# Rescheduling the attention layer's message pipeline: loads issued one step earlier, message matmuls and table adds one step later, PE and Vector work reordered within a step

A Trainium2 kernel in raw Bass, reviewed for correctness before it was run.

## The reference

~~~python
import numpy as np
import jax
import jax.numpy as jnp
def _softmax(x, axis=-1):
    return jax.nn.softmax(x, axis=axis)
def _gelu(x):
    return jax.nn.gelu(x, approximate=True)
def _silu(x):
    return jax.nn.silu(x)
def _sigmoid(x):
    return jax.nn.sigmoid(x)
def _layernorm(x, axis=-1, eps=1e-05):
    m = jnp.mean(x, axis=axis, keepdims=True)
    v = jnp.var(x, axis=axis, keepdims=True)
    return (x - m) / jnp.sqrt(v + eps)
def _scatter_add(tgt, idx, src, axis=0):
    return tgt.at[idx].add(src)
def _segment_sum(src, seg, n):
    return jax.ops.segment_sum(src, seg, n)
kernel_name = 'mk_gnn_resnorm_d2_gnn_r8_275127'
def setup_inputs(seed: int=0):
    np.random.seed(seed)
    _w = jnp.asarray
    def _rec_inputs():
        import jax
        import jax.numpy as jnp
        _gk = jax.random.key(seed)
        x = -0.0005121 + 1.001 * jax.random.normal(jax.random.fold_in(_gk, 1), (12500, 32), jnp.float32)
        src = jax.random.randint(jax.random.fold_in(_gk, 2), (200000,), 0, 12500, jnp.int32)
        dst = jnp.minimum((12500 * jax.random.uniform(jax.random.fold_in(_gk, 3), (200000,)) ** 2.0).astype(jnp.int32), 99999)
        _o = jnp.argsort(dst, stable=True)
        src = src[_o]
        dst = dst[_o]
        edge_attr3_2x32 = -8.16379e-05 + 0.999858 * jax.random.normal(jax.random.fold_in(_gk, 12), (200000, 2, 32), jnp.float32)
        return (x, src, dst, edge_attr3_2x32)
    x, src, dst, edge_attr3_2x32 = _rec_inputs()
    def _L0_gnn_setup():
        import jax, jax.numpy as jnp
        import numpy as np
        N_NODES = 12500
        N_EDGES = 200000
        D_IN, D_HID, D_OUT = (32, 64, 32)
        def sage_conv(x, edge_index, W_l, b_l, W_r, num_segments):
            src, dst = (edge_index[0], edge_index[1])
            agg = jax.ops.segment_sum(x[src], dst, num_segments=num_segments)
            return agg @ W_l.T + b_l + x @ W_r.T
        key = jax.random.key(seed)
        ks = jax.random.split(key, 8)
        x = jax.random.normal(ks[0], (N_NODES, D_IN), dtype=jnp.float32)
        edge_index = jax.random.randint(ks[1], (2, N_EDGES), 0, N_NODES, dtype=jnp.int64)
        s_in = 1.0 / np.sqrt(D_IN)
        s_hid = 1.0 / np.sqrt(D_HID)
        W_l_in = jax.random.normal(ks[2], (D_HID, D_IN), dtype=jnp.float32) * s_in
        b_l_in = jnp.zeros((D_HID,), dtype=jnp.float32)
        W_r_in = jax.random.normal(ks[3], (D_HID, D_IN), dtype=jnp.float32) * s_in
        W_l_out = jax.random.normal(ks[4], (D_OUT, D_HID), dtype=jnp.float32) * s_hid
        b_l_out = jnp.zeros((D_OUT,), dtype=jnp.float32)
        W_r_out = jax.random.normal(ks[5], (D_OUT, D_HID), dtype=jnp.float32) * s_hid
        return {'x': x, 'edge_index': edge_index, 'W_l_in': W_l_in, 'b_l_in': b_l_in, 'W_r_in': W_r_in, 'W_l_out': W_l_out, 'b_l_out': b_l_out, 'W_r_out': W_r_out}
    _L0_gnn_all = _L0_gnn_setup()
    _L0_gnn_in = {k: v for k, v in _L0_gnn_all.items() if k in ('W_l_in', 'b_l_in', 'W_r_in', 'W_l_out', 'b_l_out', 'W_r_out')}
    del _L0_gnn_all
    def _L1_gnn_setup():
        import jax, jax.numpy as jnp
        import numpy as np
        N = 6250
        E = 200000
        H = 2
        F = 32
        IN = 32
        OUT = 32
        NEG_SLOPE = 0.2
        key = jax.random.key(seed)
        ks = jax.random.split(key, 11)
        s = 0.1
        return {'feat': jax.random.normal(ks[0], (N, IN), jnp.float32), 'r_feat': jax.random.normal(ks[1], (E, H, F), jnp.float32), 'src': jax.random.randint(ks[2], (E,), 0, N), 'dst': jax.random.randint(ks[3], (E,), 0, N), 'W1': jax.random.normal(ks[4], (IN, OUT), jnp.float32) * s, 'b1': jnp.zeros((OUT,), jnp.float32), 'W2s': jax.random.normal(ks[5], (IN, H * F), jnp.float32) * s, 'b2s': jnp.zeros((H * F,), jnp.float32), 'W2d': jax.random.normal(ks[6], (IN, H * F), jnp.float32) * s, 'b2d': jnp.zeros((H * F,), jnp.float32), 'attn': jax.random.normal(ks[7], (1, H, F), jnp.float32) * s}
    _L1_gnn_all = _L1_gnn_setup()
    _L1_gnn_in = {k: v for k, v in _L1_gnn_all.items() if k in ('W1', 'b1', 'W2s', 'b2s', 'W2d', 'b2d', 'attn')}
    del _L1_gnn_all
    return {'x': x, 'src': src, 'dst': dst, 'edge_attr3_2x32': edge_attr3_2x32, 'L0_gnn_W_l_in': _L0_gnn_in['W_l_in'], 'L0_gnn_b_l_in': _L0_gnn_in['b_l_in'], 'L0_gnn_W_r_in': _L0_gnn_in['W_r_in'], 'L0_gnn_W_l_out': _L0_gnn_in['W_l_out'], 'L0_gnn_b_l_out': _L0_gnn_in['b_l_out'], 'L0_gnn_W_r_out': _L0_gnn_in['W_r_out'], 'L1_gnn_W1': _L1_gnn_in['W1'], 'L1_gnn_b1': _L1_gnn_in['b1'], 'L1_gnn_W2s': _L1_gnn_in['W2s'], 'L1_gnn_b2s': _L1_gnn_in['b2s'], 'L1_gnn_W2d': _L1_gnn_in['W2d'], 'L1_gnn_b2d': _L1_gnn_in['b2d'], 'L1_gnn_attn': _L1_gnn_in['attn']}
def reference(x, src, dst, edge_attr3_2x32, L0_gnn_W_l_in, L0_gnn_b_l_in, L0_gnn_W_r_in, L0_gnn_W_l_out, L0_gnn_b_l_out, L0_gnn_W_r_out, L1_gnn_W1, L1_gnn_b1, L1_gnn_W2s, L1_gnn_b2s, L1_gnn_W2d, L1_gnn_b2d, L1_gnn_attn):
    import jax
    import jax.numpy as jnp
    def _L0_gnn_ref(x, edge_index, W_l_in, b_l_in, W_r_in, W_l_out, b_l_out, W_r_out):
        import jax, jax.numpy as jnp
        import numpy as np
        N_NODES = 12500
        N_EDGES = 200000
        D_IN, D_HID, D_OUT = (32, 64, 32)
        def sage_conv(x, edge_index, W_l, b_l, W_r, num_segments):
            src, dst = (edge_index[0], edge_index[1])
            agg = jax.ops.segment_sum(x[src], dst, num_segments=num_segments)
            return agg @ W_l.T + b_l + x @ W_r.T
        n = x.shape[0]
        h = sage_conv(x, edge_index, W_l_in, b_l_in, W_r_in, n)
        h = jax.nn.relu(h)
        out = sage_conv(h, edge_index, W_l_out, b_l_out, W_r_out, n)
        return out
    def _L1_gnn_ref(feat, r_feat, src, dst, W1, b1, W2s, b2s, W2d, b2d, attn):
        import jax, jax.numpy as jnp
        import numpy as np
        N = 6250
        E = 200000
        H = 2
        F = 32
        IN = 32
        OUT = 32
        NEG_SLOPE = 0.2
        n = feat.shape[0]
        feat_src = (feat @ W2s + b2s).reshape(n, H, F)
        feat_dst = (feat @ W2d + b2d).reshape(n, H, F)
        en = feat_src[src]
        ev = feat_dst[dst]
        e = jax.nn.leaky_relu(en + ev, negative_slope=NEG_SLOPE)
        e = jnp.sum(e * attn, axis=-1, keepdims=True)
        m = jax.ops.segment_max(e, dst, num_segments=n)
        m = jnp.where(jnp.isfinite(m), m, 0.0)
        ee = jnp.exp(e - m[dst])
        denom = jax.ops.segment_sum(ee, dst, num_segments=n)
        alpha = ee / jnp.maximum(denom[dst], 1e-09)
        msg = jax.nn.softmax(en * r_feat * alpha, axis=-1)
        g_agg = jax.ops.segment_sum(msg, dst, num_segments=n)
        g_sum = jnp.sum(g_agg, axis=1)
        rst = (feat + g_sum) @ W1 + b1
        return rst
    edge_index = jnp.stack([src, dst])
    x = _layernorm(x + _L0_gnn_ref(x, edge_index, L0_gnn_W_l_in, L0_gnn_b_l_in, L0_gnn_W_r_in, L0_gnn_W_l_out, L0_gnn_b_l_out, L0_gnn_W_r_out), axis=-1)
    x = _layernorm(x + _L1_gnn_ref(x, edge_attr3_2x32, src, dst, L1_gnn_W1, L1_gnn_b1, L1_gnn_W2s, L1_gnn_b2s, L1_gnn_W2d, L1_gnn_b2d, L1_gnn_attn), axis=-1)
    return x
_drawn_inputs = setup_inputs
def setup_inputs(seed=0):
    import zlib
    import numpy as np
    out = dict(_drawn_inputs(seed))
    spreads = {'L0_gnn_b_l_in': (0.0, 0.296),
     'L0_gnn_b_l_out': (0.0, 0.8),
     'L1_gnn_b1': (0.0, 0.1),
     'L1_gnn_b2s': (0.0, 0.8),
     'L1_gnn_b2d': (0.0, 0.8)}
    factors = {'edge_attr3_2x32': 8.0, 'L1_gnn_W2s': 8.0, 'L1_gnn_W2d': 8.0, 'L1_gnn_attn': 8.0}
    for name, (base, spread) in spreads.items():
        noise = np.random.default_rng([zlib.crc32(name.encode()), seed]).standard_normal(out[name].shape)
        drawn = base * np.exp(spread * noise) if base else spread * noise
        out[name] = jnp.asarray(drawn.astype(out[name].dtype))
    for name, factor in factors.items():
        out[name] = (out[name] * factor).astype(out[name].dtype)
    return out
~~~

## The kernel before

This version passed the check below.

Parts that the change does not touch are left out, as marked.

~~~python
import concourse.bass as bass
from concourse import mybir
from concourse.alu_op_type import AluOpType as ALU
from contextlib import ExitStack
F32 = mybir.dt.float32
I32 = mybir.dt.int32
ACT = mybir.ActivationFunctionType
AX = mybir.AxisListType
DVE_ENGINE = [mybir.EngineType.DVE]
SP_ENGINE = [mybir.EngineType.SP]
P = 128
HEAD = 4
K = 4
GROUP = P * K
WINDOW = 128
SLOTS = 4
SG = 2
ST = SG * K
IG = SLOTS * SG
F = 32
HID = 64
H = 2
ROW = HID + H
PART = 7
BEFORE = 3
SROWS = 64
BIG = 1.0e38
EPS = 1e-5
SLOPE = 0.2
CLAMPED = "set-up clamps the starts"
NOWHERE = 1 << 20
def sizes(n_nodes, n_edges):
# ... lines 33 to 36 left out
    return iters, groups, rows, chunks
def iterations(engine, count, body):
    body(0, True)
    with engine.Fori(1, count) as it:
        body(it, False)
class Link:
    def __init__(self, engine, sem):
        self.engine, self.sem, self.count, self.base = engine, sem, 0, 0
    def __call__(self, instruction):
        instruction.then_inc(self.sem, 1)
        self.count += 1
        self.engine.wait_ge(self.sem, self.base + self.count)
    def iteration(self, i, per_iteration, before):
        self.base, self.count = i * per_iteration + before, 0
    def after(self, total):
        self.base, self.count = 0, total
def wide(ap, at, shape):
    return ap.unsqueeze(at).to_broadcast(shape)
def build(nc, x, src, dst, edge_attr, wl_in, bl_in, wr_in, wl_out, bl_out, wr_out,
          w1, b1, w2s, b2s, w2d, b2d, attn, out):
    N, E = x.shape[0], src.shape[0]
    IT, G, J, NCH = sizes(N, E)
    LONG = K * GROUP
    NK = NCH * K
    FULLJ, RESTJ = E // LONG, E % LONG
    assert J <= P and RESTJ % K == 0 and N % K == 0
    y_dram = nc.dram_tensor("y_scratch", (NCH * GROUP, F), F32, kind="Internal").ap()
    fs_dram = nc.dram_tensor("fs_scratch", (NCH * GROUP, ROW), F32, kind="Internal").ap()
    fd_dram = nc.dram_tensor("fd_scratch", (NCH * GROUP, ROW), F32, kind="Internal").ap()
    en_dram = nc.dram_tensor("en_scratch", (IT * SLOTS, P, ST * ROW), F32, kind="Internal").ap()
    dst_dram = nc.dram_tensor("dst_scratch", ((BEFORE + G + SROWS + 1) * GROUP,), I32, kind="Internal").ap()
    dcol_dram = nc.dram_tensor("dst_columns", (P, G * K), F32, kind="Internal").ap()
    drow_dram = nc.dram_tensor("dst_rows", (J, LONG), F32, kind="Internal").ap()
    e_dram = nc.dram_tensor("scores_scratch", (G * GROUP, H), F32, kind="Internal").ap()
    nd_dram = nc.dram_tensor("stats_scratch", (NCH * GROUP, 2 * H), F32, kind="Internal").ap()
    def skewed(engine, chunks, lags, step, unroll=2, peel=0):
        loops = (chunks - HEAD - peel) // unroll
        for c in range(HEAD):
# ... lines 75 to 78 left out
        for c in range(HEAD + unroll * loops, chunks + lags):
            step(c, c % unroll, c, c)
    def inside(chunks, lo, hi, lag):
        return lo - lag >= 0 and hi - lag < chunks
    with ExitStack() as whole:
        def sb(name, shape, dt=F32, ctx=whole):
            return ctx.enter_context(nc.sbuf_tensor(name, shape, dt))
        by_slot = {stage: [whole.enter_context(nc.semaphore(f"{stage}_gathered{s}")) for s in range(SLOTS)]
                   for stage in ("sum_x", "sum_y", "scores")}
        alone = {stage: whole.enter_context(nc.semaphore(f"{stage}_gathered"))
                 for stage in ("all_x", "all_y", "scores", "messages")}
        spent = []
        def new_sem(ctx, name):
            sem = ctx.enter_context(nc.semaphore(name))
# ... lines 93 to 125 left out
        with ExitStack() as ctx:
# ... lines 127 to 147 left out
            ps_t = ctx.enter_context(nc.psum_tensor("ps_t", [P, 16, P], F32))
            ps_w = ctx.enter_context(nc.psum_tensor("ps_w", [P, 4, P], F32))
            ps_b = ctx.enter_context(nc.psum_tensor("ps_b", [P, 512], F32))
# ... lines 151 to 170 left out
            def _(pool):
                pool.iota(iota_i[:, :], [[1, P]], base=0, channel_multiplier=0).then_inc(iotas, 1)
                pool.iota(pid_i[:, :], [[0, 1]], base=0, channel_multiplier=1).then_inc(iotas, 1)
                pool.memset(nodes[:, N // GROUP:NCH, :, :], 0.0).then_inc(pads_set, 1)
                pool.memset(w_node[:, :], 0.0).then_inc(pads_set, 1)
# ... lines 176 to 330 left out
        def segment_sum_pass(tag, table_dram, table):
            with ExitStack() as ctx:
                ps = [ctx.enter_context(nc.psum_tensor(f"{tag}_ps{i}", [F, SG, WINDOW], F32)) for i in range(2)]
# ... lines 334 to 341 left out
                def _(act):
                    def iteration(it, first):
                        for s in range(SLOTS):
                            if not first:
# ... lines 346 to 351 left out
                def _(pool):
                    def iteration(it, first):
                        for s in range(SLOTS):
                            pool.wait_ge(idx_staged[s], it + 1)
                            if not first:
                                pool.wait_ge(summed[s], it)
                            pool.sem_inc(opened, 1)
                            for t in range(ST):
# ... lines 360 to 365 left out
                def _(pe):
                    def iteration(it, first):
                        for s in range(SLOTS):
                            par = s % 2
                            pe.wait_ge(onehot_ready, it * SLOTS + s + 1)
                            pe.wait_ge(gathered[s], it * (16 * ST) + 16 * ST)
                            if s >= 2 or not first:
                                pe.wait_ge(added[par], it * IG // 2 + s // 2 * SG)
                            for g in range(SG):
                                for k in range(K):
                                    m = pe.matmul(ps[par][:, g, :], gath[:, s, g * K + k, 0:F],
                                                  onehot[:, par, g * K + k, :], start=(k == 0), stop=(k == K - 1))
                            m.then_inc(summed[s], 1)
                    iterations(pe, IT, iteration)
                @block.vector
                def _(dve):
# ... lines 382 to 386 left out
                    make_onehot(0, 0)
                    def iteration(it, first):
                        _, starts = nc.values_load_multi_w_load_instructions(
                            win[0:1, bass.ds(it * IG, IG)], engines=DVE_ENGINE, min_val=0, max_val=N,
                            skip_runtime_bounds_check_because=CLAMPED)
                        for s in range(SLOTS):
                            par = s % 2
                            if s or not first:
                                dve.wait_ge(summed[(s - 1) % SLOTS], it + (1 if s else 0))
                            make_onehot(1 - par, it * IG + (s + 1) * SG)
                            dve.wait_ge(summed[s], it + 1)
                            for g in range(SG):
                                if g or s:
                                    prev_par = par if g else 1 - par
                                    prev = s // 2 * SG + g if g else (s - 1) // 2 * SG + SG
                                    dve.wait_ge(added[prev_par], it * (IG // 2) + prev)
                                else:
                                    if not first:
                                        dve.wait_ge(added[1], it * (IG // 2))
                                at = table[0:F, bass.ds(starts[s * SG + g], WINDOW)]
                                dve.tensor_tensor(at, at, ps[par][:, g, :], ALU.add).then_inc(added[par], 1)
                    iterations(dve, IT, iteration)
        NS = IT * SLOTS
        general_e = e_tab[:, BEFORE:BEFORE + G, :, :]
        NB = NK
        SLOT = SG * GROUP
        nc_general = {"min_val": 0, "max_val": 1}
        def only_if_general(engine):
            return engine.If(engine.value_load(general[0:1, 0:1], **nc_general) != 0)
        def done(engine, instruction, sem, count):
            instruction.then_inc(sem, 1)
            engine.wait_ge(sem, count)
        def general_sum(tag, rows, table, slots, fill):
            with ExitStack() as ctx:
                rel = sb(f"{tag}_rel", [P, ST], F32, ctx)
                ps = ctx.enter_context(nc.psum_tensor(f"{tag}_ps", [rows, WINDOW], F32))
# ... lines 423 to 426 left out
                block = ctx.enter_context(nc.Block())
                def over(engine, body):
                    with only_if_general(engine):
                        with engine.Fori(0, slots // SLOT) as n:
# ... lines 431 to 452 left out
                def _(pe):
                    def body(n, left):
                        pe.wait_ge(programs["filled"], (n + 1) * programs["signals"])
                        pe.sem_inc(begun, 1)
                        with pe.Fori(0, NB) as b:
                            pe.wait_ge(onehot_ready, n * NB + b + 1)
                            for t in range(ST):
                                m = pe.matmul(ps[:, :], gath[:, 0, t, 0:rows], onehot[:, 0, t, :],
                                              start=(t == 0), stop=(t == ST - 1))
                            m.then_inc(summed, 1)
                    over(pe, body)
                @block.vector
                def _(dve):
                    with only_if_general(dve):
                        done(dve, dve.memset(table[0:rows, :], 0.0), zeroed, 1)
                    def body(n, left):
# ... lines 469 to 471 left out
                        with dve.Fori(0, NB) as b:
                            step = n * NB + b + 1
                            dve.tensor_tensor(onehot[:, 0, :, :], wide(iota[:, :], 1, [P, ST, WINDOW]),
                                              wide(rel[:, :], 2, [P, ST, WINDOW]), ALU.is_equal)\
                               .then_inc(onehot_ready, 1)
                            dve.wait_ge(summed, step)
                            at = table[0:rows, bass.ds(b * WINDOW, WINDOW)]
                            done(dve, dve.tensor_tensor(at, at, ps[:, :], ALU.add), added, step)
# ... lines 480 to 553 left out
        def general_softmax():
            with ExitStack() as ctx:
# ... lines 556 to 592 left out
                def _(pool):
                    with only_if_general(pool):
                        pool.iota(idx_buf[:, 0, 0:1], [[0, 1]], base=0, channel_multiplier=1).then_inc(number_in, 1)
                @block.vector
                def _(dve):
                    link = Link(dve, link_sem)
                    with only_if_general(dve):
# ... lines 600 to 603 left out
                        for which, s in enumerate(passes):
                            with dve.Fori(0, J) as q:
                                dve.tensor_copy(number[:, :], first[:, :]).then_inc(s["asked"], 1)
                                dve.wait_ge(s["asked"], q + 1)
                                dve.wait_ge(s["rows_in"], q * 32 + 32)
# ... lines 609 to 630 left out
        def messages():
            gathered = alone["messages"]
            def fill(ctx, asked):
# ... lines 634 to 667 left out
                def on_vector(dve, n):
# ... lines 669 to 681 left out
                    link(dve.tensor_tensor(exps[:, :, :], scores, tops, ALU.subtract))
                    dve.tensor_scalar(exps[:, :, :], exps[:, :, :], 0.0, None, ALU.min).then_inc(less, 1)
                    link(dve.tensor_tensor(en, en, r, ALU.mult))
                    link(dve.tensor_reduce(weight[:, :, :], heads(en), AX.X, ALU.max))
                    link(dve.tensor_tensor(heads(en), heads(en), over(weight[:, :, :]), ALU.subtract))
                    dve.wait_ge(exp_done, n + 1)
                    link(dve.tensor_tensor(weight[:, :, :], exps[:, :, :], recips, ALU.mult))
                    dve.tensor_tensor(heads(en), heads(en), over(weight[:, :, :]), ALU.mult).then_inc(centred, 1)
                    dve.wait_ge(msg_exp, n + 1)
                    link(dve.tensor_reduce(weight[:, :, :], heads(en), AX.X, ALU.add))
                    link(dve.reciprocal(weight[:, :, :], weight[:, :, :]))
                    dve.tensor_tensor(heads(en), heads(en), over(weight[:, :, :]), ALU.mult).then_inc(filled, 1)
                return {"vector": on_vector, "gpsimd": on_gpsimd, "sync": on_sync, "scalar": on_scalar,
                        "filled": filled, "signals": 1}
# ... lines 696 to 698 left out
        with ExitStack() as ctx:
# ... lines 700 to 703 left out
            ps_x = [ctx.enter_context(nc.psum_tensor(f"ps_x{i}", [F, K, P], F32)) for i in range(2)]
            ps_h = [ctx.enter_context(nc.psum_tensor(f"ps_h{i}", [P, K, P], F32)) for i in range(2)]
            ps_y = [ctx.enter_context(nc.psum_tensor(f"ps_y{i}", [P, K, HID], F32)) for i in range(2)]
# ... lines 707 to 785 left out
        def layer_norm(dve, act_sqrt, sqrt_done, link, v, work, mean, var, result):
# ... lines 787 to 790 left out
            link(dve.tensor_reduce(var[:, :], work, AX.X, ALU.add))
            dve.tensor_scalar(var[:, :], var[:, :], 1.0 / F, EPS, ALU.mult, ALU.add).then_inc(act_sqrt, 1)
            dve.wait_ge(sqrt_done, 1)
            link(dve.reciprocal(var[:, :], var[:, :]))
            link(dve.tensor_tensor(result, v, wide(var[:, :], 2, [P, NK, F]), ALU.mult))
        with ExitStack() as ctx:
# ... lines 797 to 810 left out
            with ExitStack() as part:
                ps = part.enter_context(nc.psum_tensor("ps_agg", [P, NK, F], F32))
# ... lines 813 to 839 left out
            ps_x = [ctx.enter_context(nc.psum_tensor(f"ps_x1{i}", [F, K, P], F32)) for i in range(2)]
            ps_f = [ctx.enter_context(nc.psum_tensor(f"ps_f{i}", [P, K, 256], F32)) for i in range(2)]
            block = ctx.enter_context(nc.Block())
            WN = 2 * ROW + F
# ... lines 844 to 880 left out
            def _(dve):
                def step(c, par, lo, hi):
# ... lines 883 to 887 left out
                    if inside(NCH, lo, hi, 1):
                        dve.wait_ge(f_copied, c)
                        dve.tensor_tensor(rest[:, bass.ds(c - 1, 1), :, :].rearrange("p c k f -> p (c k) f"),
                                          nodes[:, bass.ds(c - 1, 1), :, :].rearrange("p c k f -> p (c k) f"),
                                          ps_f[1 - par][:, :, 2 * ROW:WN], ALU.add).then_inc(r_copied, 1)
                skewed(dve, NCH, 1, step)
            @block.sync
# ... lines 895 to 904 left out
        LAG = (PART + 1) * SLOTS + 1
        NS = IT * SLOTS
        assert PART * IG + BEFORE <= SROWS and IT > PART + 3
        with ExitStack() as ctx:
# ... lines 909 to 942 left out
            FIRST, LAST, SAME, JOIN, NEXT, BOTH, BOTHN, NBOTH, NBOTHN, NJOIN, NNEXT, VALUE, STATE = range(13)
            saved = sb("saved", [1, 2, H], F32, ctx)
            cin = sb("cin", [1, P], F32, ctx)
            ps_o = [ctx.enter_context(nc.psum_tensor(f"ps_o{i}", [WINDOW, K, P], F32)) for i in range(2)]
            ps_e = [ctx.enter_context(nc.psum_tensor(f"ps_e{i}", [P, K, P], F32)) for i in range(2)]
            ps_m = [ctx.enter_context(nc.psum_tensor(f"ps_m{i}", [HID, 512], F32)) for i in range(2)]
            ps_s = ctx.enter_context(nc.psum_tensor("ps_s", [P, K, P], F32))
            ps_r = ctx.enter_context(nc.psum_tensor("ps_r", [P, 512], F32))
# ... lines 951 to 961 left out
                exped, a_ready, a_turned, a_copied, s_set, e_staged = map(sem, (
                    "dst_in", "masks_made", "s_link", "e_turned", "ends_ready", "ends_turned", "cin_ready",
                    "cin_turned", "shifted", "exped", "a_ready", "a_turned", "a_copied", "s_set", "e_staged"))
            loaded = [sem(f"loaded{s}") for s in range(SLOTS)]
            (multiplied, top_ready, bias_ready, exp_done, sum_ready, rec_ready, msg_ready, oh_msg_ready, summed,
             added) = map(sem, ("multiplied", "top_ready", "bias_ready", "exp_done", "sum_ready", "rec_ready",
                                "msg_ready", "oh_msg_ready", "summed", "added"))
            block = ctx.enter_context(nc.Block())
            r_view = edge_attr.rearrange("e h f -> e (h f)")
            def is_static(it):
                return it % PART == 0 or -SLOTS < it * SLOTS - LAG < SLOTS
            def walk(engine, before, step, softmax):
                it = 0
                while it < IT:
                    if is_static(it):
                        before(it)
                        for s in range(SLOTS):
                            if it and it % PART == 0:
                                softmax(it // PART - 1, s)
                            m = it * SLOTS + s
                            step(m, m - LAG if m >= LAG else None, s)
                        it += 1
                        continue
                    end = it
                    while end < IT and not is_static(end):
                        end += 1
                    with engine.Fori(it, end) as i:
                        before(i, it * SLOTS >= LAG)
                        for s in range(SLOTS):
                            m = i * SLOTS + s
                            step(m, m - LAG if it * SLOTS >= LAG else None, s)
                    it = end
                for piece in range(SLOTS):
                    softmax((IT - 1) // PART, piece)
                n = NS - LAG
                loops = (NS - SLOTS - n) // SLOTS
                with engine.Fori(0, loops) as i:
                    before(("tail", i * SLOTS + n))
                    for u in range(SLOTS):
                        step(None, i * SLOTS + (n + u), (n + u) % SLOTS)
                for n in range(n + loops * SLOTS, NS + 2):
                    before(("tail", n))
                    step(None, n, n % SLOTS)
            def exists(n, lag):
                return n is not None and (not isinstance(n, int) or 0 <= n - lag < NS)
            def after(n, least):
                return not isinstance(n, int) or n >= least
            def slot_count(m, s, per):
                if isinstance(m, int):
                    return (m // SLOTS + 1) * per
                return (m - s) * (per // SLOTS) + per
            @block.sync
            def _(sp):
                starts = []
                def load_dst(part):
                    first = part * PART * IG * GROUP
                    for h in range(H):
                        rows = slice(h * SROWS, (h + 1) * SROWS)
                        sp.dma_start(dst_i[rows, 0:GROUP], dst_dram[first:first + SROWS * GROUP]
                                     .rearrange("(j q) -> j q", q=GROUP)).then_inc(dst_in, 16)
                        sp.dma_start(dst_i[rows, GROUP:GROUP + 1],
                                     dst_dram[first + GROUP:first + SROWS * GROUP + 1:GROUP]
                                     .rearrange("(j a) -> j a", a=1), allow_slow_non_contiguous=True)\
                          .then_inc(dst_in, 16)
                def before(it, messages=True):
                    if not isinstance(it, tuple):
                        starts[:] = nc.values_load_multi_w_load_instructions(
                            win[0:1, bass.ds(it * IG, IG)], engines=SP_ENGINE, min_val=0, max_val=N,
                            skip_runtime_bounds_check_because=CLAMPED)[1]
                def step(m, n, s):
                    if m is not None:
                        if after(m, SLOTS):
                            sp.wait_ge(spread[SG - 1], m - (SLOTS - 1))
                        for g in range(SG):
                            sp.dma_start(fdw[:, s, g, :], fd_dram[bass.ds(starts[s * SG + g], WINDOW), :])\
                              .then_inc(fd_loaded[s], 16)
                    if exists(n, 0):
                        q = s if m is None else (s - LAG) % SLOTS
                        if after(n, SLOTS):
                            sp.wait_ge(summed, n - (SLOTS - 1))
                        sp.wait_ge(en_stored[q], slot_count(n, q, 16))
                        sp.dma_start(en[:, q, :, :].rearrange("p t f -> p (t f)"),
                                     en_dram[bass.ds(n, 1), :, :].rearrange("a p f -> (a p) f"))\
                          .then_inc(loaded[q], 16)
                        for g in range(SG):
                            parts = P
                            if isinstance(n, int):
                                parts = min(P, max(0, E - (n * SG + g) * GROUP) // K)
                            if parts:
                                sp.dma_start(r[0:parts, q, g * K:(g + 1) * K, :].rearrange("p t f -> p (t f)"),
                                             r_view[bass.ds((n * SG + g) * GROUP, parts * K), :]
                                             .rearrange("(p k) f -> p (k f)", k=K)).then_inc(loaded[q], 16)
                    if m is not None:
                        sp.wait_ge(gathered[s], slot_count(m, s, 16 * ST))
                        sp.dma_start(en_dram[bass.ds(m, 1), :, :].rearrange("a p f -> (a p) f"),
                                     gath[:, s, :, :].rearrange("p t f -> p (t f)")).then_inc(en_stored[s], 16)
                def softmax(part, piece):
                    if piece == 0:
                        sp.wait_ge(masks_made, part + 1)
                        if (part + 1) * PART < IT:
                            load_dst(part + 1)
                    if piece == 3 and (part + 1) * PART >= IT:
                        for s in range(SLOTS):
                            sp.wait_ge(en_stored[s], IT * 16)
                sp.wait_ge(s_set, 1)
                load_dst(0)
                walk(sp, before, step, softmax)
            @block.gpsimd
            def _(pool):
                def iteration(it, first):
                    for s in range(SLOTS):
                        pool.wait_ge(idx_staged[s], it + 1)
                        if not first:
                            pool.wait_ge(spread[SG - 1], it * SLOTS + (s - SLOTS + 1))
                            pool.wait_ge(en_stored[s], it * 16)
                        pool.sem_inc(opened, 1)
# ... lines 1078 to 1084 left out
            def _(pe):
                def turn(m, par):
                    pe.wait_ge(onehot_ready, m + 1)
                    for g in range(SG):
                        if after(m, 1):
                            pe.wait_ge(copied[g], m)
                        for k in range(K):
                            t = pe.transpose(ps_o[g][:, k, :], onehot[:, par, g * K + k, :], ident[:, :])
                        t.then_inc(turned[g], 1)
                def step(m, n, s):
                    if m is not None:
                        turn(m + 1, (s + 1) % 2)
                        pe.wait_ge(fd_loaded[s], slot_count(m, s, 16 * SG))
                        pe.wait_ge(gathered[s], slot_count(m, s, 16 * ST))
                        for g in range(SG):
                            pe.wait_ge(copied[g], m + 1)
                            if after(m, 1):
                                pe.wait_ge(spread_used[g], m)
                            for k in range(K):
                                pe.matmul(ps_e[g][:, k, 0:ROW], oht[:, s % 2, g * K + k, :], fdw[:, s, g, :],
                                          start=True, stop=False)
                                t = pe.matmul(ps_e[g][:, k, 0:ROW], ident[:, :], gath[:, s, g * K + k, :],
                                              start=False, stop=True)
                            t.then_inc(spread[g], 1)
                    if exists(n, 1):
                        q = (s - 1 - (0 if m is None else LAG)) % SLOTS
                        par = q % 2
                        pe.wait_ge(msg_ready, n)
                        pe.wait_ge(oh_msg_ready, n)
                        if after(n, 3):
                            pe.wait_ge(added, (n - 2) * SG)
                        for g in range(SG):
                            for k in range(K):
                                t = pe.matmul(ps_m[par][:, g * WINDOW:(g + 1) * WINDOW],
                                              en[:, q, g * K + k, 0:HID], oh_msg[:, par, g * K + k, :],
                                              start=(k == 0), stop=(k == K - 1))
                        t.then_inc(summed, 1)
                def softmax(part, piece):
                    def out_and_back(n):
                        pe.wait_ge(ends_ready, part * 5 + 2 + n)
# ... lines 1125 to 1151 left out
            def _(act):
                AHEAD = SLOTS - 1
# ... lines 1154 to 1165 left out
                def step(m, n, s):
# ... lines 1167 to 1169 left out
                    if exists(n, 0):
                        q = s if m is None else (s - LAG) % SLOTS
                        act.wait_ge(bias_ready, n + 1)
                        for i in range(ST * H):
                            rows = en[:, q, i // H, i % H * F:(i % H + 1) * F]
                            e = act.activation(rows, rows, ACT.Exp, bias=bias[:, q, i:i + 1],
                                               scale=weight[:, q, i:i + 1])
                        e.then_inc(exp_done, 1)
                def softmax(part, piece):
                    if piece == 2:
                        act.wait_ge(shifted, part + 1)
# ... lines 1181 to 1186 left out
            def _(dve):
                link = Link(dve, s_link)
                starts, base = [], [0]
                def make_onehot(to, group, ready):
                    dve.tensor_tensor(
                        to, wide(iota[:, :], 1, [P, ST, WINDOW]),
                        wide(dst_rel[:, bass.ds(group, SG), :].rearrange("p g k -> p (g k)"), 2, [P, ST, WINDOW]),
                        ALU.is_equal).then_inc(ready, 1)
                def before(it, messages=True):
                    if not messages:
                        return
                    if isinstance(it, tuple):
                        n = it[1]
                    else:
                        n = it * SLOTS - LAG
                    if isinstance(n, int):
                        if n + SLOTS - 1 < 2:
                            return
                        n = min(max(n - 2, 0), NS - SLOTS)
                        base[0] = n * SG
                        first = n * SG
                    else:
                        base[0] = None
                        first = (n - 2) * SG
                    starts[:] = nc.values_load_multi_w_load_instructions(
                        win[0:1, bass.ds(first, IG)], engines=DVE_ENGINE, min_val=0, max_val=N,
                        skip_runtime_bounds_check_because=CLAMPED)[1]
                def step(m, n, s):
                    q = s if m is None else (s - LAG) % SLOTS
                    q1 = (q - 1) % SLOTS
                    if exists(n, 0):
                        dve.wait_ge(loaded[q], arrived(n, q))
                        feats = en[:, q, :, 0:HID]
                        dve.tensor_tensor(feats, feats, r[:, q, :, :], ALU.mult).then_inc(multiplied, 1)
                    if m is not None:
                        if after(m, 1):
                            dve.wait_ge(turned[SG - 1], m)
                        make_onehot(onehot[:, (s + 1) % 2, :, :], (m + 1) * SG, onehot_ready)
                    if exists(n, 0):
                        dve.wait_ge(multiplied, n + 1)
                        dve.tensor_reduce(top[:, :], en[:, q, :, 0:HID].rearrange("p t (h f) -> p t h f", h=H), AX.X,
                                          ALU.max).then_inc(top_ready, 1)
                        dve.tensor_copy(weight[:, q, :],
                                        a_tab[:, bass.ds(n * SG, SG), :, :].rearrange("p g k h -> p (g k h)"))
                    if m is not None:
                        for g in range(SG):
                            dve.wait_ge(spread[g], m + 1)
                            dve.scalar_tensor_tensor(lrelu[:, g * K:(g + 1) * K, :], ps_e[g][:, :, 0:HID], 0.0,
                                                     wide(attn_sb[:, :], 1, [P, K, HID]), ALU.max, ALU.mult)\
                               .then_inc(masked, 1)
                            dve.tensor_copy(lin[:, g * K:(g + 1) * K, :], ps_e[g][:, :, HID:ROW])\
                               .then_inc(spread_used[g], 1)
                    if exists(n, 0):
                        dve.wait_ge(top_ready, n + 1)
                        dve.scalar_tensor_tensor(bias[:, q, :], top[:, :], -1.0,
                                                 a_tab[:, bass.ds(n * SG, SG), :, :].rearrange("p g k h -> p (g k h)"),
                                                 ALU.mult, ALU.mult).then_inc(bias_ready, 1)
                    if m is not None:
                        dve.wait_ge(masked, (m + 1) * SG)
                        to = e_tab[:, bass.ds(m * SG + BEFORE, SG), :, :].rearrange("p g k h -> p (g k h)")
                        dve.tensor_reduce(to, lrelu.rearrange("p t (h f) -> p (t h) f", h=H), AX.X, ALU.add)\
                           .then_inc(reduced, 1)
                    if exists(n, 1):
                        if after(n, 3):
                            dve.wait_ge(summed, n - 2)
                        make_onehot(oh_msg[:, q1 % 2, :, :], (n - 1) * SG, oh_msg_ready)
                    if m is not None:
                        dve.wait_ge(reduced, m + 1)
                        dve.wait_ge(spread_used[SG - 1], m + 1)
                        to = e_tab[:, bass.ds(m * SG + BEFORE, SG), :, :].rearrange("p g k h -> p (g k h)")
                        dve.tensor_tensor(to, to, lin[:, :, :].rearrange("p t h -> p (t h)"), ALU.add).then_inc(scored, 1)
                    if exists(n, 1):
                        dve.wait_ge(exp_done, n)
                        dve.tensor_reduce(total[:, q1, :], en[:, q1, :, 0:HID].rearrange("p t (h f) -> p t h f", h=H),
                                          AX.X, ALU.add).then_inc(sum_ready, 1)
                    if exists(n, 2):
                        dve.wait_ge(summed, n - 1)
                        for g in range(SG):
                            if after(n, 3) or g:
                                dve.wait_ge(added, (n - 2) * SG + g)
                            j = (n - 2) * SG + g - base[0] if isinstance(n, int) else (
                                s * SG + g if m is not None else (s - (NS - LAG)) % SLOTS * SG + g)
                            to = table_a[0:HID, bass.ds(starts[j], WINDOW)]
                            dve.tensor_tensor(to, to, ps_m[q % 2][:, g * WINDOW:(g + 1) * WINDOW], ALU.add)\
                               .then_inc(added, 1)
                    if exists(n, 1):
                        dve.wait_ge(sum_ready, n)
                        dve.reciprocal(total[:, q1, :], total[:, q1, :]).then_inc(rec_ready, 1)
                        dve.wait_ge(rec_ready, n)
                        feats = en[:, q1, :, 0:HID].rearrange("p t (h f) -> p t h f", h=H)
                        dve.tensor_tensor(feats, feats,
                                          wide(total[:, q1, :].rearrange("p (t h) -> p t h", h=H), 3, [P, ST, H, F]),
                                          ALU.mult).then_inc(msg_ready, 1)
                def arrived(n, q):
                    if not isinstance(n, int):
                        return slot_count(n, q, 16 * (1 + SG))
                    count = 0
                    for i in range(q, n + 1, SLOTS):
# ... lines 1285 to 1313 left out
                def totals(part, n, is_max):
# ... lines 1315 to 1327 left out
                    link(dve.tensor_tensor_scan(back[:, ::-1], gates[:, 1:GROUP + 1][:, ::-1], f_row[:, ::-1],
                                                ends[:, 3:4], op0, op1))
                def softmax(part, piece):
                    if piece == 0:
                        dve.wait_ge(scored, min(IT, (part + 1) * PART) * SLOTS)
                        first = part * PART * IG
                        dve.tensor_copy(f_row.rearrange("p (k h g) -> p k h g", k=K, h=H),
# ... lines 1335 to 1366 left out
                    if piece == 3:
                        link(dve.tensor_scalar(back, back, 1e-9, None, ALU.max))
                        link(dve.reciprocal(back, back))
                        link(dve.tensor_tensor(e_row, e_row, back, ALU.mult))
                        dve.tensor_scalar(e_row, e_row, 2.0, None, ALU.min).then_inc(a_ready, 1)
                        dve.wait_ge(a_turned, part + 1)
                        lo = part * PART * IG - (SG if part else 0)
# ... lines 1374 to 1389 left out
        with ExitStack() as ctx:
# ... lines 1391 to 1394 left out
            ps = ctx.enter_context(nc.psum_tensor("ps_out", [P, NK, F], F32))
# ... lines 1396 to 1427 left out
_INS = ["x", "src", "dst", "edge_attr3_2x32", "L0_gnn_W_l_in", "L0_gnn_b_l_in", "L0_gnn_W_r_in", "L0_gnn_W_l_out",
        "L0_gnn_b_l_out", "L0_gnn_W_r_out", "L1_gnn_W1", "L1_gnn_b1", "L1_gnn_W2s", "L1_gnn_b2s", "L1_gnn_W2d",
        "L1_gnn_b2d", "L1_gnn_attn"]
def kernel(**inputs):
# ... lines 1432 to 1436 left out
    for name in _INS:
        a = np.ascontiguousarray(inputs[name])
        arrays[f"in_{name}"] = a
        args.append(nc.dram_tensor(f"in_{name}", a.shape, mybir.dt.from_np(a.dtype), kind="ExternalInput").ap())
    out = nc.dram_tensor("out", arrays["in_x"].shape, F32, kind="ExternalOutput").ap()
# ... lines 1442 to 1444 left out
~~~

## The change

The attention pass walks the edge slots once, with score work on slot m and message work on slot n = m - LAG. The change gives some cross-engine hand-offs more time. The sync engine fetches `en` and the edge features one step ahead, PE multiplies message n-2 instead of n-1, and Vector adds message n-3 instead of n-2. Within a step, PE runs the score matmuls before the next one-hot transposes, and Vector produces the exp bias before it waits for the scores. `walk` takes its lag as a parameter, and its tail gains one step to drain the longer pipeline.

~~~diff
--- before.py
+++ after.py
@@ -967,40 +967,40 @@
              added) = map(sem, ("multiplied", "top_ready", "bias_ready", "exp_done", "sum_ready", "rec_ready",
                                 "msg_ready", "oh_msg_ready", "summed", "added"))
             block = ctx.enter_context(nc.Block())
             r_view = edge_attr.rearrange("e h f -> e (h f)")
-            def is_static(it):
-                return it % PART == 0 or -SLOTS < it * SLOTS - LAG < SLOTS
-            def walk(engine, before, step, softmax):
+            def walk(engine, before, step, softmax, lag=LAG):
+                def is_static(it):
+                    return it % PART == 0 or -SLOTS < it * SLOTS - lag < SLOTS
                 it = 0
                 while it < IT:
                     if is_static(it):
                         before(it)
                         for s in range(SLOTS):
                             if it and it % PART == 0:
                                 softmax(it // PART - 1, s)
                             m = it * SLOTS + s
-                            step(m, m - LAG if m >= LAG else None, s)
+                            step(m, m - lag if m >= lag else None, s)
                         it += 1
                         continue
                     end = it
                     while end < IT and not is_static(end):
                         end += 1
                     with engine.Fori(it, end) as i:
-                        before(i, it * SLOTS >= LAG)
+                        before(i, it * SLOTS >= lag)
                         for s in range(SLOTS):
                             m = i * SLOTS + s
-                            step(m, m - LAG if it * SLOTS >= LAG else None, s)
+                            step(m, m - lag if it * SLOTS >= lag else None, s)
                     it = end
                 for piece in range(SLOTS):
                     softmax((IT - 1) // PART, piece)
-                n = NS - LAG
+                n = NS - lag
                 loops = (NS - SLOTS - n) // SLOTS
                 with engine.Fori(0, loops) as i:
                     before(("tail", i * SLOTS + n))
                     for u in range(SLOTS):
                         step(None, i * SLOTS + (n + u), (n + u) % SLOTS)
-                for n in range(n + loops * SLOTS, NS + 2):
+                for n in range(n + loops * SLOTS, NS + 3):
                     before(("tail", n))
                     step(None, n, n % SLOTS)
             def exists(n, lag):
                 return n is not None and (not isinstance(n, int) or 0 <= n - lag < NS)
@@ -1011,8 +1011,9 @@
                     return (m // SLOTS + 1) * per
                 return (m - s) * (per // SLOTS) + per
             @block.sync
             def _(sp):
+                AHEAD = LAG - 1
                 starts = []
                 def load_dst(part):
                     first = part * PART * IG * GROUP
                     for h in range(H):
@@ -1035,9 +1036,9 @@
                         for g in range(SG):
                             sp.dma_start(fdw[:, s, g, :], fd_dram[bass.ds(starts[s * SG + g], WINDOW), :])\
                               .then_inc(fd_loaded[s], 16)
                     if exists(n, 0):
-                        q = s if m is None else (s - LAG) % SLOTS
+                        q = s if m is None else (s - AHEAD) % SLOTS
                         if after(n, SLOTS):
                             sp.wait_ge(summed, n - (SLOTS - 1))
                         sp.wait_ge(en_stored[q], slot_count(n, q, 16))
                         sp.dma_start(en[:, q, :, :].rearrange("p t f -> p (t f)"),
@@ -1064,9 +1065,9 @@
                         for s in range(SLOTS):
                             sp.wait_ge(en_stored[s], IT * 16)
                 sp.wait_ge(s_set, 1)
                 load_dst(0)
-                walk(sp, before, step, softmax)
+                walk(sp, before, step, softmax, AHEAD)
             @block.gpsimd
             def _(pool):
                 def iteration(it, first):
                     for s in range(SLOTS):
@@ -1092,9 +1093,8 @@
                             t = pe.transpose(ps_o[g][:, k, :], onehot[:, par, g * K + k, :], ident[:, :])
                         t.then_inc(turned[g], 1)
                 def step(m, n, s):
                     if m is not None:
-                        turn(m + 1, (s + 1) % 2)
                         pe.wait_ge(fd_loaded[s], slot_count(m, s, 16 * SG))
                         pe.wait_ge(gathered[s], slot_count(m, s, 16 * ST))
                         for g in range(SG):
                             pe.wait_ge(copied[g], m + 1)
@@ -1105,15 +1105,16 @@
                                           start=True, stop=False)
                                 t = pe.matmul(ps_e[g][:, k, 0:ROW], ident[:, :], gath[:, s, g * K + k, :],
                                               start=False, stop=True)
                             t.then_inc(spread[g], 1)
-                    if exists(n, 1):
-                        q = (s - 1 - (0 if m is None else LAG)) % SLOTS
+                        turn(m + 1, (s + 1) % 2)
+                    if exists(n, 2):
+                        q = (s - 2 - (0 if m is None else LAG)) % SLOTS
                         par = q % 2
-                        pe.wait_ge(msg_ready, n)
-                        pe.wait_ge(oh_msg_ready, n)
-                        if after(n, 3):
-                            pe.wait_ge(added, (n - 2) * SG)
+                        pe.wait_ge(msg_ready, n - 1)
+                        pe.wait_ge(oh_msg_ready, n - 1)
+                        if after(n, 4):
+                            pe.wait_ge(added, (n - 3) * SG)
                         for g in range(SG):
                             for k in range(K):
                                 t = pe.matmul(ps_m[par][:, g * WINDOW:(g + 1) * WINDOW],
                                               en[:, q, g * K + k, 0:HID], oh_msg[:, par, g * K + k, :],
@@ -1199,16 +1200,16 @@
                         n = it[1]
                     else:
                         n = it * SLOTS - LAG
                     if isinstance(n, int):
-                        if n + SLOTS - 1 < 2:
+                        if n + SLOTS - 1 < 3:
                             return
-                        n = min(max(n - 2, 0), NS - SLOTS)
+                        n = min(max(n - 3, 0), NS - SLOTS)
                         base[0] = n * SG
                         first = n * SG
                     else:
                         base[0] = None
-                        first = (n - 2) * SG
+                        first = (n - 3) * SG
                     starts[:] = nc.values_load_multi_w_load_instructions(
                         win[0:1, bass.ds(first, IG)], engines=DVE_ENGINE, min_val=0, max_val=N,
                         skip_runtime_bounds_check_because=CLAMPED)[1]
                 def step(m, n, s):
@@ -1227,21 +1228,20 @@
                         dve.tensor_reduce(top[:, :], en[:, q, :, 0:HID].rearrange("p t (h f) -> p t h f", h=H), AX.X,
                                           ALU.max).then_inc(top_ready, 1)
                         dve.tensor_copy(weight[:, q, :],
                                         a_tab[:, bass.ds(n * SG, SG), :, :].rearrange("p g k h -> p (g k h)"))
+                        dve.wait_ge(top_ready, n + 1)
+                        dve.scalar_tensor_tensor(bias[:, q, :], top[:, :], -1.0,
+                                                 a_tab[:, bass.ds(n * SG, SG), :, :].rearrange("p g k h -> p (g k h)"),
+                                                 ALU.mult, ALU.mult).then_inc(bias_ready, 1)
                     if m is not None:
                         for g in range(SG):
                             dve.wait_ge(spread[g], m + 1)
                             dve.scalar_tensor_tensor(lrelu[:, g * K:(g + 1) * K, :], ps_e[g][:, :, 0:HID], 0.0,
                                                      wide(attn_sb[:, :], 1, [P, K, HID]), ALU.max, ALU.mult)\
                                .then_inc(masked, 1)
                             dve.tensor_copy(lin[:, g * K:(g + 1) * K, :], ps_e[g][:, :, HID:ROW])\
                                .then_inc(spread_used[g], 1)
-                    if exists(n, 0):
-                        dve.wait_ge(top_ready, n + 1)
-                        dve.scalar_tensor_tensor(bias[:, q, :], top[:, :], -1.0,
-                                                 a_tab[:, bass.ds(n * SG, SG), :, :].rearrange("p g k h -> p (g k h)"),
-                                                 ALU.mult, ALU.mult).then_inc(bias_ready, 1)
                     if m is not None:
                         dve.wait_ge(masked, (m + 1) * SG)
                         to = e_tab[:, bass.ds(m * SG + BEFORE, SG), :, :].rearrange("p g k h -> p (g k h)")
                         dve.tensor_reduce(to, lrelu.rearrange("p t (h f) -> p (t h) f", h=H), AX.X, ALU.add)\
@@ -1258,17 +1258,17 @@
                     if exists(n, 1):
                         dve.wait_ge(exp_done, n)
                         dve.tensor_reduce(total[:, q1, :], en[:, q1, :, 0:HID].rearrange("p t (h f) -> p t h f", h=H),
                                           AX.X, ALU.add).then_inc(sum_ready, 1)
-                    if exists(n, 2):
-                        dve.wait_ge(summed, n - 1)
+                    if exists(n, 3):
+                        dve.wait_ge(summed, n - 2)
                         for g in range(SG):
-                            if after(n, 3) or g:
-                                dve.wait_ge(added, (n - 2) * SG + g)
-                            j = (n - 2) * SG + g - base[0] if isinstance(n, int) else (
+                            if after(n, 4) or g:
+                                dve.wait_ge(added, (n - 3) * SG + g)
+                            j = (n - 3) * SG + g - base[0] if isinstance(n, int) else (
                                 s * SG + g if m is not None else (s - (NS - LAG)) % SLOTS * SG + g)
                             to = table_a[0:HID, bass.ds(starts[j], WINDOW)]
-                            dve.tensor_tensor(to, to, ps_m[q % 2][:, g * WINDOW:(g + 1) * WINDOW], ALU.add)\
+                            dve.tensor_tensor(to, to, ps_m[q1 % 2][:, g * WINDOW:(g + 1) * WINDOW], ALU.add)\
                                .then_inc(added, 1)
                     if exists(n, 1):
                         dve.wait_ge(sum_ready, n)
                         dve.reciprocal(total[:, q1, :], total[:, q1, :]).then_inc(rec_ready, 1)
~~~

## The check

The check is the build for the chip, then a run in the instruction-level simulator with its race detector on. The run must end, and the outputs must be finite and agree with the reference within bounds. The ways it can end:

A. it passes
B. a data race: two accesses to the same memory (SBUF, PSUM or DRAM) that nothing orders, a PSUM bank conflict among them
C. a semaphore race: a wait that different increments can meet, or an increment or clear that is not ordered with a wait and can change what the wait sees
D. deadlock or hang: instructions wait on each other for ever, whether the build finds the cycle, the simulator stops, or the run times out
E. NaN or inf turns up in an output or on the way
F. wrong values: finite, but they differ from the reference by more than the check allows
G. a read of memory that was never written or still holds another tile's data, or an access out of bounds
H. the build refuses the kernel: no space, an operand or instruction that the hardware rules do not allow, or a check of the builder such as low-precision accumulation
I. the chip stops the program with an error

## The review, before the run

The numbers below assume IT = ceil(200000/4096) = 49, so NS = 196 and LAG = 33. `sizes` is not shown. The sync engine's lag becomes 32.

**Walk and tail.**
- With lag 32 the static trips are multiples of 7 and it = 8. SP's first dynamic message trip is it = 9, n = 4, so `summed >= n - 3` starts at 1.
- SP's main loop ends at n = 163. Its tail loop covers 164..191 and the static rest covers 192..198, with loads only below 196.
- The other engines run 163..190 and then 191..198. `NS + 3` is needed for Vector's add of message 195 at n = 198, and it is there.
- On SP, `(s - AHEAD) % SLOTS` equals s, which is n % 4. `slot_count` therefore divides exactly.

**`en` and `r` slots (4).** SP writes slot n%4 after `summed >= n - 3`, so message n-4 has left PE. That also implies its multiply, exp and normalise are done. PE runs message n-4 at its step m-1 while SP is at step m, so the slack falls from three steps to one. This is the place that deserves the least trust, so the cycle was traced:
- PE step m-1 needs `fd_loaded` and `gathered` for m-1, the one-hot for m (Vector step m-1), and the message from Vector step m-2.
- Vector step m-1 needs `loaded` for m-34, which SP issued at step m-2.
- Nothing there needs SP step m, so there is no cycle.

Around the softmax pieces, SP waits `masks_made` from Vector piece 0. The visible waits there do not lead to a later SP step. `dst_in` for a part was requested one part earlier.

**PE reorder.**
- `spread(m)` needs `copied >= m + 1`, which comes from `turn(m)` in the previous step. `turn(m + 1)` needs `copied >= m + 1` and the one-hot from Vector step m, which is issued before Vector waits on `spread`.
- ACT's copy code is hidden. Moving the transposes later only strengthens the order between `oht` reads and the next copy.
- Vector's `turned >= m` still guards the one-hot parity.

**`ps_m` (two banks).** PE writes message n-2 after `added >= (n - 3) * SG`, so message n-4, the last user of the bank, is fully added. `after(n, 4)` is exactly the first reuse. Vector reads message n-3 after `summed >= n - 2`. The bank is `q1 % 2`, the parity of n-1, which is also that of n-3. PE's concurrent write goes to the other bank.

**`oh_msg`.** Message n-1 overwrites message n-3 after `summed >= n - 2`, and `after(n, 3)` still fits. PE's `msg_ready >= n - 1` and `oh_msg_ready >= n - 1` are the counts for message n-2.

**Window starts.**
- The dynamic base is (n-3)*SG and j = s*SG+g. In the tail loop (s - 163) % 4 = u, which is right.
- At it = 8, n = -1 returns early, and no step there has n >= 3. At it = 9, n = 3 gives base 0 and j = 0..7.
- At n = 198 the base clamps to 192 * SG and j is 6 and 7, inside the eight loaded values.

**Bias moved up.** `top` is still guarded by `top_ready`. `weight` has no increment of its own, but the later `bias_ready` on the same in-order engine covers it. The old tail already ran exactly this instruction sequence. Slots of `bias` and `weight` are reused four steps later, after `exp_done` has been seen.

**Uninitialised reads and shapes.** `r` is loaded partially only at n = 195, which is static on both SP and Vector. `arrived` counts it as before, and the rest of that slot holds older finite data. No shape or dtype changed. PSUM allocation is unchanged at eight banks.

**Numerics.** Messages are added in the same order with the same operations.

**Remaining doubt.** A hidden use of the now-local `is_static`, or a hidden ACT wait, could object. Nothing visible suggests either.

Chances: A 90%, B 3%, C 1%, D 3%, E 0.5%, F 1%, G 0.5%, H 0.8%, I 0.2%.

Forecast: A

## The result

The version failed with a data race.

~~~text
RaceCondition: Single-core race (core 0)
WRITE(lin) without proper synchronization with prior op READ(lin) which is DVE instruction #1380, but this WRITE is only synchronized with DVE instructions through #1379.
Prior Instruction I-10870 : DVE TensorTensor wait:S[e_spread_used1]>=1 out=[dt.float32@e_tab_set+24:[[3672, 128], [1, 16]]] in=[dt.float32@e_tab_set+24:[[3672, 128], [1, 16]], dt.float32@lin_set:[[16, 128], [1, 16]]] op=AluOpType.add  update:S[e_scored]++1
Current Instruction I-10875 : DVE TensorCopy out=[dt.float32@lin_set:[[16, 128], [1, 8]]] in=[dt.float32@ps_e0_set+64:[[512, 128], [128, 4], [1, 2]]]  update:S[e_spread_used0]++1
~~~

## The repair

A later version passed the same check. Against the failing version:

~~~diff
--- before.py
+++ after.py
@@ -1228,18 +1228,20 @@
                         dve.tensor_reduce(top[:, :], en[:, q, :, 0:HID].rearrange("p t (h f) -> p t h f", h=H), AX.X,
                                           ALU.max).then_inc(top_ready, 1)
                         dve.tensor_copy(weight[:, q, :],
                                         a_tab[:, bass.ds(n * SG, SG), :, :].rearrange("p g k h -> p (g k h)"))
                         dve.wait_ge(top_ready, n + 1)
                         dve.scalar_tensor_tensor(bias[:, q, :], top[:, :], -1.0,
                                                  a_tab[:, bass.ds(n * SG, SG), :, :].rearrange("p g k h -> p (g k h)"),
                                                  ALU.mult, ALU.mult).then_inc(bias_ready, 1)
                     if m is not None:
+                        if after(m, 1):
+                            dve.wait_ge(scored, m)
                         for g in range(SG):
                             dve.wait_ge(spread[g], m + 1)
                             dve.scalar_tensor_tensor(lrelu[:, g * K:(g + 1) * K, :], ps_e[g][:, :, 0:HID], 0.0,
                                                      wide(attn_sb[:, :], 1, [P, K, HID]), ALU.max, ALU.mult)\
                                .then_inc(masked, 1)
                             dve.tensor_copy(lin[:, g * K:(g + 1) * K, :], ps_e[g][:, :, HID:ROW])\
                                .then_inc(spread_used[g], 1)
                     if m is not None:
                         dve.wait_ge(masked, (m + 1) * SG)
~~~

## Why

The buffer is `lin`. It has one copy and is used again on every step. In step m Vector writes it twice with `dve.tensor_copy(lin[:, g * K:(g + 1) * K, :], ps_e[g][:, :, HID:ROW])`. It then reads it in `dve.tensor_tensor(to, to, lin[:, :, :].rearrange("p t h -> p (t h)"), ALU.add).then_inc(scored, 1)`. Step m's write must come after step m-1's read, and Vector's steps had no wait on that read's own semaphore, `scored`.

**What ordered the two before.** The order came by way of PE.
- PE's step m began with `turn(m + 1, (s + 1) % 2)`, whose `pe.wait_ge(onehot_ready, m + 1)` becomes `onehot_ready >= m + 2`.
- The increment to m + 2 comes from the one-hot Vector makes at the start of its own step m, after the add of step m-1 in Vector's stream.
- PE incremented `spread` after that wait, so Vector's `dve.wait_ge(spread[g], m + 1)` also proved the earlier add finished.
- The detector counts such a proof as covering every earlier compute instruction of the engine: its message says "synchronized with DVE instructions through #1379".

**What the change removed.** `turn(m + 1)` now stands after `t.then_inc(spread[g], 1)`. The matmuls of step m follow `turn(m)` from PE's step m-1 and no later turn. That turn waited for the one-hot of Vector's step m-1, made before that step's reduce and add.

**The reported pair.** The earlier instruction writes `e_tab_set+24`. An offset of BEFORE * K * H = 3 * 4 * 2 = 24 means m = 0, and its wait `S[e_spread_used1]>=1` agrees. The later one fills the first eight elements of `lin` from `ps_e0`, so g = 0; the next such copy in program order belongs to step 1.
- In step 1, `spread[0] >= 2` formerly followed `onehot_ready >= 3`, a one-hot made after the add of step 0.
- It now follows `onehot_ready >= 2`, made before that add.
- `turned[1] >= 1` and PE's `spread_used[g] >= 1` also rest on instructions before the add.
- In those steps the furthest point Vector has proved about itself comes from `dve.wait_ge(reduced, m + 1)`, for the reduce just before the add. That fits "through #1379".

**Extent.** LAG is (7 + 1) * 4 + 1 = 33. From step 33 to the end of the score walk, `dve.wait_ge(multiplied, n + 1)` waits for a multiply issued after the previous add, which restores the proof. The gap therefore lies in the fill, steps 1 to 32. Waits around the softmax pieces, such as `dve.wait_ge(scored, ...)`, cover some of those steps.

**The repair.** It adds `if after(m, 1):` and `dve.wait_ge(scored, m)` ahead of the group loop. Each step's add increments `scored` once, so m means the adds of steps 0 to m-1 are complete. Step 0 has no earlier read and is skipped. This is a real completion wait on the reader. It cures the missing order and does not merely silence the check, and the repaired version passed.

PE's new order, the earlier loads, the later message stages and the moved bias all stay in the passing version. Of these, only the move of `turn` cost the order on `lin`. Moving `turn` back alone should also restore it: not run. `lrelu` did not need the new wait, because `reduced` already covers its reader.

**Not settled.** The first one-hot and `turn(0)` are left out above, so the counts rest on the visible waits. How the tool numbers waits, and how many later steps it would have flagged, is not shown.

## On a chip

Harm on a chip looks unlikely but is not shown: both accesses are in Vector's one in-order queue, the read comes first, and a one-hot and a `scalar_tensor_tensor` stand between them. The Trainium skill's page "VectorE: DVE Perf Modes" measures stale data for a read after a write with no wait, cured by one intervening op, and gives no measurement for a write after a read. This rests on that page and the code order, not on a run.

## The review in hindsight

The review went wrong under "PE reorder" by an omission. Its sentence "Moving the transposes later only strengthens the order between `oht` reads and the next copy." agrees with the visible code, but it asked what the move did to `oht`, and not what the wait inside `turn` had been proving to Vector. One bullet earlier it had the needed edge in hand, "the one-hot from Vector step m, which is issued before Vector waits on `spread`", but drew nothing from it about Vector's own earlier reads.

`lin` does not appear in the review at all. Listing the single-copy buffers that Vector rewrites each step gives `top`, `lrelu` and `lin`. `lrelu` has the wait on `reduced` between its reader and the next writer. For `lin` a search of the printed code for a wait on `scored` finds only the one in softmax piece 0, so in the fill steps before that piece its protection had to come through `spread`. Tracing `spread >= 2` back through the new PE order ends at the one-hot of step 0, before the add.

Under "PE reorder" the review also treated steps with and without message work alike. From step 33 the wait on `multiplied` closes the gap, so the fill had to be traced separately. Its place of least trust, the `en` slots, was not where the run failed, and it gave B 3%.

## What to carry to other kernels

When a wait is moved after a signal on one engine, list everything that signal used to prove to its receiver, including that the receiver's own earlier instructions were done. For each single-copy buffer rewritten every trip, name the wait that orders the last read before the next write, even when both are on one engine. Trace a pipeline's fill separately, because waits that exist only in the steady state can hide a gap there.
